# Staged transformer: linear, softmax and causal attention, router and expert layers

A Trainium2 kernel in raw Bass, and a series of changes to it. Each change is traced through the code, then its result is given.

The kernel holds 2048 tokens of 128 features in SBUF and runs a series of stages, each with its own semaphores that are cleared before an all-engine barrier. In the softmax stage every step handles one weight group and batch as 16 units of one head and one query tile: the tensor engine makes scores, transposes and value products, the vector engine takes maxima and reciprocals, the scalar engine exponentiates, and GPSIMD normalises. The causal stage has no softmax: the vector engine multiplies transposed scores by a table of decays or a triangle, and the tensor engine sums the value products of one head in a PSUM bank. Loops are pipelined, so each engine runs some units ahead or behind, and the next step's projections are made inside the current one. Counting semaphores, several of them with initial credits, order the reuse of PSUM banks and SBUF regions.

## The inputs

The reference program's inputs, by name, type and shape:

~~~text
L0_attn_x: float32 [4, 512, 128]
L0_attn_w_qkv: float32 [384, 128]
L0_attn_w_out: float32 [128, 128]
L0_attn_b_out: float32 [128]
L0_ffn_ln1_w: float32 [4, 128]
L0_ffn_ln2_w: float32 [4, 128]
L0_ffn_wq: float32 [4, 128, 1024]
L0_ffn_wk: float32 [4, 128, 256]
L0_ffn_wv: float32 [4, 128, 256]
L0_ffn_wo: float32 [4, 1024, 128]
L0_ffn_wr: float32 [4, 128, 8]
L0_ffn_wg: float32 [4, 8, 128, 256]
L0_ffn_wu: float32 [4, 8, 128, 256]
L0_ffn_wd: float32 [4, 8, 256, 128]
L1_attn_ln1_w: float32 [2, 128]
L1_attn_ln1_b: float32 [2, 128]
L1_attn_ln2_w: float32 [2, 128]
L1_attn_ln2_b: float32 [2, 128]
L1_attn_WQ: float32 [2, 8, 128, 16]
L1_attn_WK: float32 [2, 8, 128, 16]
L1_attn_WV: float32 [2, 8, 128, 16]
L1_attn_gn_w: float32 [2, 128]
L1_attn_gn_b: float32 [2, 128]
L1_attn_WG: float32 [2, 128, 128]
L1_attn_WO: float32 [2, 128, 128]
L1_attn_ffn_w1: float32 [2, 128, 512]
L1_attn_ffn_b1: float32 [2, 512]
L1_attn_ffn_w2: float32 [2, 512, 128]
L1_attn_ffn_b2: float32 [2, 128]
L1_ffn_W_A: float32 [8, 64, 128]
L1_ffn_W_B: float32 [8, 256, 64]
L1_ffn_W_up: float32 [8, 256, 128]
L1_ffn_W_down: float32 [8, 128, 256]
L2_attn_Wq: float32 [1024, 128]
L2_attn_Wk: float32 [1024, 128]
L2_attn_Wv: float32 [1024, 128]
L2_attn_Wo: float32 [128, 1024]
L2_attn_q_gamma: float32 [64]
L2_attn_q_beta: float32 [64]
L2_attn_k_gamma: float32 [64]
L2_attn_k_beta: float32 [64]
L2_ffn_Wq: float32 [128, 128]
L2_ffn_Wk: float32 [128, 128]
L2_ffn_Wv: float32 [128, 128]
L2_ffn_Wo: float32 [128, 128]
L2_ffn_bo: float32 [128]
L2_ffn_Wr: float32 [128, 8]
L2_ffn_We1: float32 [8, 128, 512]
L2_ffn_be1: float32 [8, 512]
L2_ffn_We2: float32 [8, 512, 128]
L2_ffn_be2: float32 [8, 128]
L2_ffn_ln1_g: float32 [128]
L2_ffn_ln1_b: float32 [128]
L2_ffn_ln2_g: float32 [128]
L2_ffn_ln2_b: float32 [128]
L3_attn_w_qkv: float32 [384, 128]
L3_attn_w_o: float32 [128, 128]
L3_ffn_weights: float32 [128, 128]
L3_ffn_scale: float32 [128]
L3_ffn_bias: float32 [128]
~~~

## The kernel

This version passes the check below. Parts that the changes do not touch are left out, as marked.

~~~python
import numpy as np
import concourse.bass as bass
from concourse import mybir
from contextlib import ExitStack, contextmanager, nullcontext
F32 = mybir.dt.float32
BF16 = mybir.dt.bfloat16
ACT = mybir.ActivationFunctionType
ALU = mybir.AluOpType
AX = mybir.AxisListType
B, S, D = 4, 512, 128
T = B * S
CH = 512
NC = T // CH
P = 128
L0_LAYERS, L1_LAYERS = 4, 2
class Memory:
    pass
@contextmanager
def stage(nc, names):
    with ExitStack() as held:
        sems = {n: held.enter_context(nc.semaphore(n)) for n in names.split()}
        with nc.Block() as block:
            yield block, sems
        for sem in sems.values():
            nc.gpsimd.sem_clear(sem)
        nc.all_engine_barrier()
class Chain:
    def __init__(self, eng, sem, per_round=0, round_=0):
        self.eng, self.sem, self.n, self.base = eng, sem, 0, round_ * per_round
        self.per_round = per_round
    def add(self, ins):
        ins.then_inc(self.sem, 1)
        self.n += 1
        return self.n
    def wait(self, n=None):
        self.eng.wait_ge(self.sem, self.base + (self.n if n is None else n))
    def link(self, ins):
        self.add(ins)
        self.wait()
    def close(self):
        assert self.n == self.per_round, (self.n, self.per_round)
def load_columns(nc, pairs):
    with stage(nc, "loaded") as (block, s):
        @block.sync
        def _(sp):
            for out, src in pairs:
                sp.dma_start(out, src).then_inc(s["loaded"], 16)
            sp.wait_ge(s["loaded"], 16 * len(pairs))
# ... lines 49 to 113 left out
def linear_attention_stage(nc, m, a):
    H, HD = 16, 8
    NT = S // P
# ... lines 117 to 126 left out
    with stage(nc, "q_ps kv_ps q_min q_exp k_min k_exp q_done k_done v_step sums_ps sums_done "
# ... lines 128 to 156 left out
        def _(act):
            nc.scalar.preload_act_table_set("natural_log_exp_and_others")
            for b in range(B):
                act.wait_ge(s["q_min"], b + 1)
                nc.scalar.activation(qe, qe, ACT.Exp).then_inc(s["q_exp"], 1)
                act.wait_ge(s["k_min"], b + 1)
                nc.scalar.activation(ke, ke, ACT.Exp).then_inc(s["k_exp"], 1)
        @block.vector
        def _(dve):
            step = Chain(dve, s["v_step"])
            kps = m.psum[:, 1:3, :].rearrange("p g (t n) -> p (g t) n", t=2)
            for b in range(B):
# ... lines 169 to 173 left out
                nc.vector.tensor_scalar(ke, kps[:, :, 0:128], 0.0, None, ALU.min).then_inc(s["k_min"], 1)
                nc.vector.tensor_copy(kv[:, 0:NT, 128:256], kps[:, :, 128:256])
                dve.wait_ge(s["q_exp"], b + 1)
                nc.vector.scalar_tensor_tensor(q, m.psum[:, 0, :], 0.0, qe, ALU.max, ALU.add).then_inc(s["q_done"], 1)
                dve.wait_ge(s["k_exp"], b + 1)
                nc.vector.scalar_tensor_tensor(kv[:, 0:NT, 0:128], kps[:, :, 0:128], 0.0, ke, ALU.max, ALU.add)\
                    .then_inc(s["k_done"], 1)
                dve.wait_ge(s["sums_ps"], b + 1)
# ... lines 182 to 188 left out
                nc.vector.tensor_tensor(o, m.psum[:, 6, :], rden, ALU.mult).then_inc(s["o_done"], 1)
                dve.wait_ge(s["y_ps"], b + 1)
                nc.vector.scalar_tensor_tensor(m.s[:, b * CH:(b + 1) * CH], m.psum[:, 7, :], bo,
                                               m.x[:, b * CH:(b + 1) * CH], ALU.add, ALU.add)
class SoftmaxShape:
    def __init__(self, rows, stacks, causal, rope, q_scale, y_scale):
        self.rows, self.stacks, self.causal, self.rope = rows, stacks, causal, rope
        self.q_scale, self.y_scale = q_scale, y_scale
        self.per_stack = P // rows
        self.v_cols = rows if rope else P
        at = 0
        self.at = {}
        for name, width in (("k", P), ("kr", P * rope), ("q", P * stacks), ("qr", P * stacks * rope),
                            ("v", self.v_cols), ("wo", P * stacks)):
            self.at[name] = at
            at += width
        self.cols = at
GROUPS = 4
UNITS = 16
def softmax_attention_stage(nc, m, sh, weights, first_group):
    NT = S // P
    tiles = lambda u: (u % NT + 1) if sh.causal else NT
    head = lambda u: u // NT
    stack = lambda u: head(u) // sh.per_stack
    rows = lambda u: slice(head(u) % sh.per_stack * sh.rows, (head(u) % sh.per_stack + 1) * sh.rows)
    per_stack_units = sh.per_stack * NT
    PROJ = sh.stacks + 2
    V_STEPS = (1 + sh.stacks) * (1 if sh.rope else 0)
    T_BANK, O_BANK, W_BANK = 3, 5, 6
    steps = GROUPS * B
    FREE = 4
    TL, VL = 3, 4
    PROJ_AT = [8, 10, 12, 14][-PROJ:]
    def col(slot, name, k=0, width=P):
        return m.w[:, slot, sh.at[name] + k * P:sh.at[name] + k * P + width]
    hb = lambda slot: m.hb[:, slot, :]
    kT = lambda slot: m.tmp1[:, slot * CH:(slot + 1) * CH]
    qT = lambda slot, k: m.tmp2[:, (2 * slot + k) * CH:(2 * slot + k + 1) * CH]
    v = lambda slot: m.tmp1[:, 1024 + slot * CH:1024 + slot * CH + NT * sh.v_cols].rearrange("p (t n) -> p t n", t=NT)
    ropes = lambda i: m.tmp3[:, i * CH:(i + 1) * CH]
    oT = lambda k: m.tmp4[:, k * CH:(k + 1) * CH]
    pT = lambda u: m.tmp4[:, 1024 + u % 2 * CH:1024 + u % 2 * CH + tiles(u) * P]
    bank = lambda u: u % 3 if u < UNITS - 1 else 1
    s_before = lambda u: next(d for d in range(1, UNITS) if bank((u - d) % UNITS) == bank(u))
    scores_ps = lambda u: m.psum[:, bank(u), 0:tiles(u) * P]
    p = lambda u: m.p[:, u % 4, 0:tiles(u) * P]
    neg_max, row_sum, row_inv = m.small[:, 0:16], m.small[:, 16:32], m.small[:, 32:48]
    with stage(nc, "loaded0 loaded1 proj_ps proj_done s_ready max_ready exp_done inv_ready p_ready t_ready "
                   "pt_by_act pt_by_dve pv_done o_done y_ready y_done v_step") as (block, s):
        loaded = (s["loaded0"], s["loaded1"])
        def unit_of(n, j):
            return (n, j) if j < UNITS else (n + 1, j - UNITS)
        def wait_pt(eng, n, u):
            eng.wait_ge((s["pt_by_act"], s["pt_by_dve"])[u % 2], n * (UNITS // 2) + u // 2 + 1 + FREE)
        @block.sync
        def _(sp):
            def load(g, b, slot):
                sp.dma_start(m.w[:, slot, 0:sh.cols], weights[bass.ds(first_group + g, 1)].rearrange("o p n -> p (o n)"))\
                    .then_inc(loaded[slot], 16)
                sp.dma_start(hb(slot), m.h[:, bass.ds(b * CH, CH)]).then_inc(loaded[slot], 16)
# ... lines 249 to 260 left out
        def _(pe):
            def project(n, r, slot, k):
                if k == 0:
                    pe.wait_ge(loaded[slot], 32 * r + 32)
                    if not isinstance(n, int):
                        pe.wait_ge(s["y_done"], n)
                else:
                    pe.wait_ge(s["proj_done"], PROJ * n + k)
                if k == PROJ - 1:
                    for t in range(NT):
                        last = nc.tensor.matmul(m.psum[:, W_BANK, t * sh.v_cols:(t + 1) * sh.v_cols],
                                                hb(slot)[:, t * P:(t + 1) * P],
                                                col(slot, "v", width=sh.v_cols), start=True, stop=True)
                else:
                    a, b = ("k", 0) if k == 0 else ("q", k - 1)
                    last = nc.tensor.matmul(m.psum[:, W_BANK, :], col(slot, a, b), hb(slot), start=True, stop=True)
                    if sh.rope:
                        last = nc.tensor.matmul(m.psum[:, W_BANK + 1, :], col(slot, a + "r", b), hb(slot),
                                                start=True, stop=True)
                last.then_inc(s["proj_ps"], 1)
            def scores(n, u, slot):
                if u == 0:
                    pe.wait_ge(s["proj_done"], PROJ * n + PROJ)
                pe.wait_ge(s["exp_done"], UNITS * n + u - s_before(u) + 1 + FREE)
                out, w = scores_ps(u), tiles(u) * P
                last = nc.tensor.matmul(out, qT(slot, stack(u))[rows(u), u % NT * P:(u % NT + 1) * P],
                                        kT(slot)[rows(u), 0:w], start=True, stop=not sh.causal)
                if sh.causal:
                    last = nc.tensor.matmul(out[:, w - P:w], m.ident_bf[:], m.causal_bf[:], start=False, stop=True)
                last.then_inc(s["s_ready"], 1)
            def transposes(n, u):
                pe.wait_ge(s["p_ready"], UNITS * n + u + 1)
                pe.wait_ge((s["pt_by_act"], s["pt_by_dve"])[u % 2], n * (UNITS // 2) + u // 2 + FREE)
                for t in range(tiles(u)):
                    last = nc.tensor.transpose(m.psum[:, T_BANK + u % 2, t * P:(t + 1) * P],
                                               p(u)[:, t * P:(t + 1) * P], m.ident[:])
                last.then_inc(s["t_ready"], 1)
            def values(n, u, slot):
                if u % per_stack_units == 0:
                    pe.wait_ge(s["o_done"], sh.stacks * n + stack(u) + 1)
                wait_pt(pe, n, u)
                c = slice(0, sh.rows) if sh.rope else rows(u)
                for t in range(tiles(u)):
                    last = nc.tensor.matmul(m.psum[rows(u), O_BANK, u % NT * P:(u % NT + 1) * P],
                                            v(slot)[:, t, c], pT(u)[:, t * P:(t + 1) * P],
                                            start=t == 0, stop=t == tiles(u) - 1)
                last.then_inc(s["pv_done"], 1)
            for k in range(PROJ):
                project(0, 0, 0, k)
            for j in range(VL):
                scores(0, j, 0)
                if j >= TL:
                    transposes(0, j - TL)
            with pe.Fori(0, steps // 2) as r:
                for slot in range(2):
                    n = 2 * r + slot
                    for j in range(VL, UNITS + VL):
                        n_j, u = unit_of(n, j)
                        scores(n_j, u, slot if j < UNITS else 1 - slot)
                        transposes(*unit_of(n, j - TL))
                        values(n, j - VL, slot)
# ... lines 322 to 329 left out
        def _(act):
            nc.scalar.preload_act_table_set("natural_log_exp_and_others")
            def exponential(n, u):
                act.wait_ge(s["max_ready"], UNITS * n + u + 1)
                act.wait_ge(s["t_ready"], UNITS * n + u - 3 + FREE)
                nc.scalar.activation(p(u), scores_ps(u), ACT.Exp,
                                     bias=neg_max[:, u:u + 1], accum_out=row_sum[:, u:u + 1])\
                    .then_inc(s["exp_done"], 1)
            def evacuate(n, u):
                act.wait_ge(s["t_ready"], UNITS * n + u + 1 + FREE)
                act.wait_ge(s["pv_done"], UNITS * n + u - 1 + FREE)
                nc.scalar.copy(pT(u), m.psum[:, T_BANK + u % 2, 0:tiles(u) * P]).then_inc(s["pt_by_act"], 1)
            act.sem_inc(s["exp_done"], FREE)
            act.sem_inc(s["pt_by_act"], FREE)
            for j in range(VL):
                exponential(0, j)
                if j >= TL and (j - TL) % 2 == 0:
                    evacuate(0, j - TL)
            with act.Fori(0, steps // 2) as r:
                for slot in range(2):
                    n = 2 * r + slot
                    for j in range(VL, UNITS + VL):
                        exponential(*unit_of(n, j))
                        if (j - TL) % 2 == 0:
                            evacuate(*unit_of(n, j - TL))
        @block.gpsimd
        def _(pool):
            def normalise(n, u):
                pool.wait_ge(s["inv_ready"], UNITS * n + u + 1)
                nc.gpsimd.tensor_tensor(p(u), p(u), row_inv[:, u:u + 1].to_broadcast([P, tiles(u) * P]), ALU.mult)\
                    .then_inc(s["p_ready"], 1)
            for j in range(VL - 1):
                normalise(0, j)
            with pool.Fori(0, steps // 2) as r:
                for slot in range(2):
                    for j in range(VL - 1, UNITS + VL - 1):
                        normalise(*unit_of(2 * r + slot, j))
        @block.vector
        def _(dve):
            w0, w1 = m.psum[:, W_BANK, :], m.psum[:, W_BANK + 1, :]
            def projected(n, slot, k, chain):
                dve.wait_ge(s["proj_ps"], PROJ * n + k + 1)
                if k == PROJ - 1:
                    last = nc.vector.tensor_copy(v(slot), w0[:, 0:NT * sh.v_cols].rearrange("p (t n) -> p t n", t=NT))
                elif sh.rope:
                    out, tab = (kT(slot), 0) if k == 0 else (qT(slot, k - 1), 2)
                    nc.vector.tensor_tensor(out, w0, ropes(tab), ALU.mult)
                    chain.link(nc.vector.tensor_tensor(m.rot[:], w1, ropes(tab + 1), ALU.mult))
# ... lines 378 to 380 left out
                else:
                    last = nc.vector.tensor_scalar(qT(slot, k - 1), w0, sh.q_scale, None, ALU.mult)
                last.then_inc(s["proj_done"], 1)
            def maximum(n, u):
                dve.wait_ge(s["s_ready"], UNITS * n + u + 1)
                nc.vector.tensor_reduce(neg_max[:, u:u + 1], scores_ps(u), AX.X, ALU.max, negate=True)\
                    .then_inc(s["max_ready"], 1)
            def inverse(n, u):
                dve.wait_ge(s["exp_done"], UNITS * n + u + 1 + FREE)
                nc.vector.reciprocal(row_inv[:, u:u + 1], row_sum[:, u:u + 1]).then_inc(s["inv_ready"], 1)
            def evacuate(n, u):
                dve.wait_ge(s["t_ready"], UNITS * n + u + 1 + FREE)
                dve.wait_ge(s["pv_done"], UNITS * n + u - 1 + FREE)
                nc.vector.tensor_copy(pT(u), m.psum[:, T_BANK + u % 2, 0:tiles(u) * P]).then_inc(s["pt_by_dve"], 1)
            def step(r, slot, b):
                n = 2 * r + slot
                chain = Chain(dve, s["v_step"], V_STEPS, n + 1)
                for j in range(VL, UNITS + VL):
                    maximum(*unit_of(n, j))
                    inverse(*unit_of(n, j - 1))
                    if (j - TL) % 2 == 1:
                        evacuate(*unit_of(n, j - TL))
                    if j - 1 in PROJ_AT:
                        projected(n + 1, 1 - slot, PROJ_AT.index(j - 1), chain)
                    last = j == UNITS + VL - 1
                    if (j - VL) % per_stack_units == 0 and j > VL or last:
                        u = UNITS - 1 if last else j - VL - 1
                        dve.wait_ge(s["pv_done"], UNITS * n + u + 1 + FREE)
                        if stack(u) == 0:
                            dve.wait_ge(s["y_ready"], n + 1)
                        nc.vector.tensor_copy(oT(stack(u)), m.psum[:, O_BANK, :]).then_inc(s["o_done"], 1)
                dve.wait_ge(s["y_ready"], n + 1 + 1)
                xb = m.x[:, bass.ds(b * CH, CH)]
                nc.vector.scalar_tensor_tensor(xb, w0, sh.y_scale, xb, ALU.mult, ALU.add).then_inc(s["y_done"], 1)
                dve.wait_ge(s["y_done"], n + 2)
                chain.close()
            for name, credit in (("o_done", 1), ("y_done", 1), ("y_ready", 1), ("t_ready", FREE), ("pv_done", FREE),
                                 ("pt_by_dve", FREE)):
                dve.sem_inc(s[name], credit)
            chain = Chain(dve, s["v_step"], V_STEPS)
# ... lines 421 to 432 left out
NE, NT_ALL = 8, T // P
def router_stage(nc, m, kind, weights, scratch):
# ... lines 435 to 443 left out
    with stage(nc, "logits squared sums root top exps probs comb comb_t comb_s stored v_step a_step") as (block, s):
# ... lines 445 to 475 left out
        def _(dve):
# ... lines 477 to 486 left out
            def best(src, largest, onehot):
                link(nc.vector.tensor_reduce(largest, src, AX.X, ALU.max))
                link(nc.vector.tensor_tensor(eq, src, over_e(largest), ALU.is_ge))
                link(nc.vector.tensor_tensor(cand, eq, iota, ALU.mult))
                link(nc.vector.tensor_reduce(first, cand, AX.X, ALU.min))
                link(nc.vector.tensor_tensor(onehot, cand, over_e(first), ALU.is_equal))
# ... lines 493 to 513 left out
            dve.wait_ge(s["comb_t"], 1)
            nc.vector.tensor_copy(m.big[:, 896:1024], m.psum[:, 4, 0:128]).then_inc(s["comb_s"], 1)
        @block.sync
        def _(sp):
            sp.wait_ge(s["comb_s"], 1)
            sp.dma_start(scratch.rearrange("e (t k) -> (e t) k", k=P), m.big[:, 896:1024]).then_inc(s["stored"], 16)
            sp.wait_ge(s["stored"], 16)
class ExpertShape:
# ... lines 522 to 533 left out
def experts_stage(nc, m, sh, weights, first, scratch):
    FT, LAG = sh.tiles, 2
    U = NC * FT
    PAIRS = 2 if sh.kind == "lowrank" else 3
    gelu, low = sh.kind in ("gelu", "ffn"), sh.kind == "lowrank"
    single = sh.kind == "ffn"
    SLOTS = 1 if single else 2
# ... lines 541 to 552 left out
    with stage(nc, "loaded0 loaded1 low_ps low_done gu_ps act_done h_done y_mm y_done acc_done") as (block, s):
        loaded = (s["loaded0"], s["loaded1"])
        @block.sync
        def _(sp):
            def load(e, slot):
                sp.dma_start(m.w[:, slot, 0:sh.cols], weights[bass.ds(first + e, 1)].rearrange("o p n -> p (o n)"))\
                    .then_inc(loaded[slot], 16)
                if single:
                    return
                sp.dma_start(m.gates[:, slot, :], scratch[bass.ds(e, 1)].to_broadcast([P, T])).then_inc(loaded[slot], 16)
            for slot in range(SLOTS):
                load(slot, slot)
# ... lines 565 to 576 left out
                    def low_rank(c):
                        if c >= 2:
                            pe.wait_ge(s["low_done"], NC * e + c - 1)
                        nc.tensor.matmul(low_bank(c), w(slot, "a", width=64), h(c), start=True, stop=True)\
                            .then_inc(s["low_ps"], 1)
# ... lines 582 to 624 left out
        def _(dve):
            dve.sem_inc(s["y_done"], 1)
            dve.sem_inc(s["acc_done"], 1)
            with rounds(dve) as r:
                for slot in range(SLOTS):
                    e = 2 * r + slot
                    def low_copy(c):
                        dve.wait_ge(s["low_ps"], NC * e + c + 1)
                        if c >= 2:
                            dve.wait_ge(s["gu_ps"], U * e + (c - 1) * FT)
                        nc.vector.tensor_copy(low_sb(c), low_bank(c)).then_inc(s["low_done"], 1)
                    for k in range(U + LAG):
# ... lines 637 to 647 left out
                        if j >= 0 and j % FT == FT - 1:
# ... lines 649 to 655 left out
                            if single:
                                last = nc.vector.tensor_scalar(part(c), y_bank(c), w(slot, "b2", width=1), None, ALU.add)
                            elif gelu:
                                last = nc.vector.scalar_tensor_tensor(part(c), y_bank(c), w(slot, "b2", width=1), gate,
                                                                      ALU.add, ALU.mult)
                            else:
                                last = nc.vector.tensor_tensor(part(c), y_bank(c), gate, ALU.mult)
                            last.then_inc(s["y_done"], 1)
        @block.gpsimd
        def _(pool):
            with rounds(pool) as r:
                for slot in range(SLOTS):
                    e = 2 * r + slot
                    for c in range(NC):
                        pool.wait_ge(s["y_done"], NC * e + c + 2)
                        acc = m.x[:, c * CH:(c + 1) * CH]
                        nc.gpsimd.tensor_tensor(acc, acc, part(c), ALU.add).then_inc(s["acc_done"], 1)
class CausalShape:
    def __init__(self, retention):
        self.retention = retention
        self.rows = 32 if retention else 64
        self.heads = P // self.rows
        self.groups = 2 if retention else 8
        names = "q qr k kr v wg wo" if retention else "q k v wo"
        self.at = {n: i * P for i, n in enumerate(names.split())}
        self.early = self.at["wo"]
        self.cols = len(self.at) * P + (2 if retention else 0)
def causal_attention_stage(nc, m, sh, weights, first_group, decays=None):
    NT, HEADS, G, ret = S // P, sh.heads, sh.groups, sh.retention
    U = HEADS * NT
    width = lambda u: (NT - u % NT) * P
    rows = lambda u: slice(u // NT * sh.rows, (u // NT + 1) * sh.rows)
    BANKS, O_BANK, STAT_BANK = 2, 3, 4 if ret else 6
    QK_BANK, V_BANK = (6, 6) if ret else (4, 2)
    LAG, FREE = 2, 4
    NORMS = 1 if ret else 2
    PROJ = 3 if ret else 2
    heads_of = lambda t: t.rearrange("p (h n) -> p h n", n=64)
    V_STEPS = 4
    steps = G * B
    late_load = 32 if ret else 16
    col = lambda slot, name: m.w[:, slot, sh.at[name]:sh.at[name] + P]
    wo = lambda slot: m.late[:, slot, 0:P]
    norm_column = lambda slot, i: m.late[:, slot, P + i:P + i + 1]
    hb = lambda slot: m.hb[:, slot, :]
    part = lambda t, i: t[:, i * CH:(i + 1) * CH]
    qT, kT = (lambda slot: part(m.tmp1, slot)), (lambda slot: part(m.tmp1, 2 + slot))
    v = lambda slot: part(m.tmp2, slot).rearrange("p (t n) -> p t n", t=NT)
    oT, gate = m.oT[:], lambda slot: part(m.tmp2, 2 + slot)
    sT = lambda u: m.p[:, u % 4, 0:width(u)]
    sq, rstd = (lambda i: part(m.tmp3, i)), (lambda i: part(m.tmp3, 2 + i))
    stat_ps = lambda i: m.psum[:, STAT_BANK + i, :]
    s_bank = lambda u: m.psum[:, u % BANKS, 0:width(u)]
    FRONT = {3: "q", 5: "k", 7: "v", 9: "gate"} if ret else {2: "qk", 3: "v", 5: "variances"}
    xpos = lambda i: part(m.tmp4, i)
    table = lambda slot, u: (m.gates[:, slot, u // NT * CH:u // NT * CH + width(u)] if ret
                             else m.tri[:, 0:width(u)])
    qk_ps = (m.psum[:, QK_BANK, :], m.psum[:, QK_BANK + 1, :])
    block_mean = m.block16 if ret else m.block64
    with stage(nc, "early0 early1 late0 late1 weights_centred proj_ps proj_done raw_ready mean_ps centred squared var_ps log_ready rstd_ready "
                   "normed s_ready s_done pv_done o_done gate_ps gate_done y_ready y_done v_step") as (block, s):
        early, late = (s["early0"], s["early1"]), (s["late0"], s["late1"])
        @block.sync
        def _(sp):
            packed = lambda g, c: weights[bass.ds(first_group + g, 1)][:, :, c].rearrange("o p n -> p (o n)")
            def load_early(g, b, slot):
                sp.dma_start(m.w[:, slot, 0:sh.early], packed(g, slice(0, sh.early))).then_inc(early[slot], 16)
                sp.dma_start(hb(slot), m.h[:, bass.ds(b * CH, CH)]).then_inc(early[slot], 16)
            def load_late(g, slot):
                sp.dma_start(m.late[:, slot, 0:sh.cols - sh.early], packed(g, slice(sh.early, sh.cols)))\
                    .then_inc(late[slot], 16)
                if ret:
                    sp.dma_start(m.gates[:, slot, :], decays[bass.ds(g, 1)].rearrange("o p n -> p (o n)"))\
                        .then_inc(late[slot], 16)
            for slot in range(2):
                load_early(0, slot, slot)
                load_late(0, slot)
            sp.wait_ge(s["proj_done"], PROJ)
            if ret:
                sp.wait_ge(s["gate_ps"], 1)
            load_early(0, 2, 0)
# ... lines 737 to 748 left out
        def unit_of(n, j):
            return (n, j) if j < U else (n + 1, j - U)
        @block.tensor
        def _(pe):
            def mean(n, i, raw):
                pe.wait_ge(s["raw_ready"], NORMS * n + i + 1)
                nc.tensor.matmul(stat_ps(i), block_mean, raw, start=True, stop=True).then_inc(s["mean_ps"], 1)
            def variance(n, i):
                pe.wait_ge(s["squared"], NORMS * n + i + 1)
                nc.tensor.matmul(stat_ps(i), block_mean, sq(i), start=True, stop=True).then_inc(s["var_ps"], 1)
            def front(n, r, slot, what):
                if what in ("q", "qk"):
                    if ret:
                        pe.wait_ge(early[slot], 32 * r + 32)
                    else:
                        pe.wait_ge(s["weights_centred"], n + 1)
                        if not isinstance(n, int):
                            pe.wait_ge(s["normed"], NORMS * n)
                    if not isinstance(n, int):
                        pe.wait_ge(s["y_done"], n)
                        if ret:
                            pe.wait_ge(s["gate_done"], n)
                if what in ("q", "k", "qk"):
                    if what == "k":
                        pe.wait_ge(s["proj_done"], PROJ * n + 1)
                    for bank, name in enumerate({"q": ("q", "qr"), "k": ("k", "kr"), "qk": ("q", "k")}[what]):
                        last = nc.tensor.matmul(m.psum[:, QK_BANK + bank, :], col(slot, name), hb(slot),
                                                start=True, stop=True)
                    last.then_inc(s["proj_ps"], 1)
                elif what == "v":
                    if ret:
                        pe.wait_ge(s["proj_done"], PROJ * n + PROJ - 1)
                    for t in range(NT):
                        last = nc.tensor.matmul(m.psum[:, V_BANK, t * P:(t + 1) * P], hb(slot)[:, t * P:(t + 1) * P],
                                                col(slot, "v"), start=True, stop=True)
                    last.then_inc(s["proj_ps"], 1)
                elif what == "gate":
                    nc.tensor.matmul(m.psum[:, QK_BANK + 1, :], col(slot, "wg"), hb(slot), start=True, stop=True)\
                        .then_inc(s["gate_ps"], 1)
                else:
                    for i in range(2):
                        variance(n, i)
            def scores(n, u, slot):
                if u == 0:
                    pe.wait_ge(s["proj_done"], PROJ * n + PROJ)
                    if not ret:
                        pe.wait_ge(s["normed"], NORMS * n + NORMS)
                pe.wait_ge(s["s_done"], U * n + u - BANKS + 1 + FREE)
                t = u % NT
                nc.tensor.matmul(s_bank(u), kT(slot)[rows(u), t * P:(t + 1) * P],
                                 qT(slot)[rows(u), t * P:CH], start=True, stop=True).then_inc(s["s_ready"], 1)
            def values(n, u, slot):
                if u == 0:
                    pe.wait_ge(s["o_done"], n + 1)
                pe.wait_ge(s["s_done"], U * n + u + 1 + FREE)
                t = u % NT
                nc.tensor.matmul(m.psum[rows(u), O_BANK, t * P:CH], v(slot)[:, t, rows(u)], sT(u),
                                 start=t == 0, stop=t == NT - 1).then_inc(s["pv_done"], 1)
            for what in FRONT.values():
                front(0, 0, 0, what)
            for j in range(LAG):
                scores(0, j, 0)
            with pe.Fori(0, steps // 2) as r:
                for slot in range(2):
                    n = 2 * r + slot
                    for j in range(LAG, U + LAG):
                        scores(*unit_of(n, j), slot if j < U else 1 - slot)
                        values(n, j - LAG, slot)
                        if j in FRONT:
                            front(n + 1, r + slot, 1 - slot, FRONT[j])
                    if ret:
                        mean(n, 0, oT)
                        variance(n, 0)
# ... lines 822 to 828 left out
        def _(act):
            nc.scalar.preload_act_table_set("natural_log_exp_and_others")
            def norms(n, which, xs):
                for i, x in zip(which, xs):
                    if ret:
                        act.wait_ge(s["centred"], NORMS * n + i + 1)
                    elif i == 0:
                        act.wait_ge(s["proj_ps"], PROJ * n + 1)
                    nc.scalar.activation(sq(i), x, ACT.Square).then_inc(s["squared"], 1)
                for i in which:
                    act.wait_ge(s["var_ps"], NORMS * n + i + 1)
                    if not isinstance(n, int):
                        act.wait_ge(s["normed"], NORMS * n)
                    nc.scalar.activation(rstd(i), stat_ps(i), ACT.Ln, bias=m.eps5).then_inc(s["log_ready"], 1)
                    act.wait_ge(s["log_ready"], NORMS * n + i + 1)
                    nc.scalar.activation(rstd(i), rstd(i), ACT.Exp, scale=-0.5).then_inc(s["rstd_ready"], 1)
            def silu(n, slot):
                act.wait_ge(s["gate_ps"], n + 1)
                nc.scalar.activation(gate(slot), m.psum[:, QK_BANK + 1, :], ACT.Silu).then_inc(s["gate_done"], 1)
            if ret:
                silu(0, 0)
            else:
                norms(0, (0, 1), qk_ps)
            with act.Fori(0, steps // 2) as r:
                for slot in range(2):
                    n = 2 * r + slot
                    if ret:
                        silu(n + 1, 1 - slot)
                        act.wait_ge(s["s_ready"], U * n + 1)
                        norms(n, (0,), (oT,))
                    else:
                        norms(n + 1, (0, 1), qk_ps)
        @block.vector
        def _(dve):
            w0, w1 = m.psum[:, QK_BANK, :], m.psum[:, QK_BANK + 1, :]
            out_ps = m.psum[:, V_BANK, :]
            def centre(n, i, x):
                dve.wait_ge(s["mean_ps"], NORMS * n + i + 1)
                nc.vector.tensor_tensor(x, x, stat_ps(i), ALU.subtract).then_inc(s["centred"], 1)
            def scale(n, i, src, x, weight, bias, chain, slot):
                dve.wait_ge(s["rstd_ready"], NORMS * n + i + 1)
                chain.link(nc.vector.tensor_tensor(x, src, rstd(i), ALU.mult))
                last = nc.vector.tensor_scalar(x, x, weight, bias, ALU.mult, ALU.add)
                if ret:
                    chain.link(last)
                    last = nc.vector.tensor_tensor(x, x, gate(slot), ALU.mult)
                last.then_inc(s["normed"], 1)
            def front(n, r, slot, what, chain):
                if what in ("q", "k"):
                    i = "qk".index(what)
                    out = (qT(slot), kT(slot))[i]
                    dve.wait_ge(s["proj_ps"], PROJ * n + i + 1)
                    nc.vector.tensor_tensor(out, w0, xpos(2 * i), ALU.mult)
                    chain.link(nc.vector.tensor_tensor(m.rot[:], w1, xpos(2 * i + 1), ALU.mult))
                    nc.vector.tensor_tensor(out, out, m.rot[:], ALU.add).then_inc(s["proj_done"], 1)
                elif what == "qk":
                    dve.wait_ge(early[slot], 32 * r + 32)
                    w = heads_of(m.w[:, slot, 0:2 * P])
                    sums = m.small[:, 0:4]
                    chain.link(nc.vector.tensor_reduce(sums, w, AX.X, ALU.add))
                    chain.link(nc.vector.tensor_scalar(sums, sums, 1.0 / 64, None, ALU.mult))
                    nc.vector.tensor_tensor(w, w, sums.rearrange("p (h o) -> p h o", o=1).to_broadcast([P, 4, 64]),
                                            ALU.subtract).then_inc(s["weights_centred"], 1)
                elif what == "v":
                    dve.wait_ge(s["proj_ps"], PROJ * n + PROJ)
                    nc.vector.tensor_copy(v(slot), out_ps.rearrange("p (t n) -> p t n", t=NT))\
                        .then_inc(s["proj_done"], 1 if ret else 2)
                elif what == "variances":
                    for i, x in enumerate((qT(slot), kT(slot))):
                        scale(n, i, qk_ps[i], x, m.cols[:, 8 + 2 * i:9 + 2 * i], m.cols[:, 9 + 2 * i:10 + 2 * i], chain, slot)
            def weigh(n, r, u, slot):
                if ret and u == 0:
                    dve.wait_ge(late[slot], late_load * r + late_load)
                dve.wait_ge(s["s_ready"], U * n + u + 1)
                dve.wait_ge(s["pv_done"], U * n + u - 3 + FREE)
                nc.vector.tensor_tensor(sT(u), s_bank(u), table(slot, u), ALU.mult).then_inc(s["s_done"], 1)
            def step(r, slot, b):
                n = 2 * r + slot
                chain = Chain(dve, s["v_step"], V_STEPS, n + 1)
                for j in range(LAG, U + LAG):
                    if j in FRONT and FRONT[j] == "qk":
                        front(n + 1, r + slot, 1 - slot, "qk", chain)
                    if j - 1 in FRONT and FRONT[j - 1] != "qk":
                        front(n + 1, r + slot, 1 - slot, FRONT[j - 1], chain)
                    n_j, u = unit_of(n, j)
                    weigh(n_j, r if j < U else r + slot, u, slot if j < U else 1 - slot)
                dve.wait_ge(s["pv_done"], U * n + U + FREE)
                nc.vector.tensor_copy(oT, m.psum[:, O_BANK, :]).then_inc(s["o_done"], 1)
                if ret:
                    dve.wait_ge(s["o_done"], n + 2)
                    dve.sem_inc(s["raw_ready"], 1)
                    centre(n, 0, oT)
                    dve.wait_ge(s["gate_done"], n + 1)
                    dve.wait_ge(s["centred"], n + 1)
                    scale(n, 0, oT, oT, norm_column(slot, 0), norm_column(slot, 1), chain, slot)
                dve.wait_ge(s["y_ready"], n + 1)
                xb = m.x[:, bass.ds(b * CH, CH)]
                nc.vector.tensor_tensor(xb, out_ps, xb, ALU.add).then_inc(s["y_done"], 1)
                dve.wait_ge(s["y_done"], n + 2)
                chain.close()
            dve.sem_inc(s["o_done"], 1)
            dve.sem_inc(s["y_done"], 1)
            for name in ("s_done", "pv_done"):
                dve.sem_inc(s[name], FREE)
            chain = Chain(dve, s["v_step"], V_STEPS)
# ... lines 934 to 951 left out
        def _(pe):
            pe.wait_ge(s["signs"], 1)
            for c in range(NC):
                nc.tensor.matmul(m.psum[:, c, :], w, x(c), start=True, stop=True).then_inc(s["y_ps"], 1)
# ... lines 956 to 966 left out
def build(nc, a, first=1, stages=99):
    with ExitStack() as held:
        def sb(name, shape, dt=F32):
            return held.enter_context(nc.sbuf_tensor(name, shape, dt))
# ... lines 971 to 987 left out
        m.psum = held.enter_context(nc.psum_tensor("psum", [P, 8, CH], F32))
# ... lines 989 to 993 left out
        scratch = nc.dram_tensor("gates_by_expert", [NE, T], F32, kind="Internal").ap()
# ... lines 995 to 997 left out
            def _(dve):
                nc.vector.tensor_copy(m.ident_bf[:], m.ident[:])
                nc.vector.tensor_copy(m.causal_bf[:], part("causal"))
# ... lines 1001 to 1056 left out
            def _(sp):
                sp.dma_start(a["out"], m.x[:]).then_inc(s["stored"], 16)
                sp.wait_ge(s["stored"], 16)
CONST_PARTS = [("mean_w", 128), ("ones", 128), ("ident", 128), ("block8", 128), ("eps5", 1), ("eps6", 1), ("iota8", 8),
               ("block16", 128), ("block64", 128), ("tri", 512), ("causal", 128)]
CONST_AT = {n: sum(w for _, w in CONST_PARTS[:i]) for i, (n, _) in enumerate(CONST_PARTS)}
CONST_COLS = sum(w for _, w in CONST_PARTS)
def constants():
    i = np.arange(P)
    parts = {
# ... lines 1067 to 1072 left out
        "iota8": np.tile(np.arange(8.0) - 8, (P, 1)),
# ... lines 1074 to 1076 left out
def layout(i):
    return {
# ... lines 1079 to 1088 left out
        "l2a_qk": columns(*(np.tile(i["L2_attn_" + n], 2) for n in ("q_gamma", "q_beta", "k_gamma", "k_beta"))),
# ... lines 1090 to 1101 left out
def rows_to_columns(w):
    w = w.reshape(*w.shape[:-2], -1, P, w.shape[-1])
    return np.moveaxis(w, -3, -2).reshape(*w.shape[:-3], P, -1)
def l0f_attention_weights(i):
    L, HD = L0_LAYERS, 64
# ... lines 1107 to 1118 left out
def l0f_rope_tables():
    d = np.arange(P) % 64
    inv = (1.0 / np.float32(10000.0) ** (np.arange(0, 64, 2, dtype=np.float32) / np.float32(64))).astype(np.float32)
    ang = (np.arange(S, dtype=np.float32)[None, :] * inv[d % 32][:, None]).astype(np.float32)
    cos, sin = np.cos(ang), np.sin(ang) * np.where(d < 32, -1, 1)[:, None]
    return np.concatenate([cos, sin, cos / 8, sin / 8], 1).astype(np.float32)
def pad_heads(w, heads, head_dim, rows):
    w = w.reshape(*w.shape[:-1], heads, head_dim)
    w = np.concatenate([w, np.zeros((*w.shape[:-1], rows - head_dim), w.dtype)], -1)
    w = w.reshape(*w.shape[:-2], heads * rows // P, P)
    return np.moveaxis(w, -2, 0)
def padded_attention_weights(wq, wk, wv, wo):
    k, q, v = (pad_heads(w, 16, 8, 32) for w in (wk, wq, wv))
    o = np.moveaxis(pad_heads(wo.T, 16, 8, 32), -1, -2)
    out = np.concatenate([k, q, v, o], 2)
    return np.concatenate([out, out[:1]], 0)
def retention_weights(i):
    L = L1_LAYERS
# ... lines 1137 to 1145 left out
def xpos_tables():
# ... lines 1147 to 1153 left out
    for t, sg in ((cos * scale, 1), (sin * scale, sign), (cos / scale, 1), (sin / scale, sign)):
        t = (np.repeat(t, 2, axis=-1).astype(np.float32) * sg).T
        out.append(np.tile(np.concatenate([t, np.zeros((16, S))], 0), (4, 1)))
    return np.concatenate(out, 1).astype(np.float32)
def decay_tables():
    gammas = 1.0 - np.exp(np.linspace(np.log(1.0 / 32), np.log(1.0 / 64), 8))
    diff = (np.arange(S)[None, :] - np.arange(P)[:, None]).astype(np.float64)
    d = np.where(diff >= 0, gammas[:, None, None] ** np.maximum(diff, 0), 0.0)
    d = d.reshape(2, 4, P, S).transpose(0, 2, 1, 3).reshape(2, P, 4 * S).astype(np.float32)
    return np.concatenate([d, d[:1]], 0)
def l2_attention_weights(i):
    split = lambda w: w.T.reshape(D, 8, P).transpose(1, 0, 2)
    wo = i["L2_attn_Wo"].T.reshape(8, P, D)
    out = np.concatenate([split(i["L2_attn_Wq"]), split(i["L2_attn_Wk"]), split(i["L2_attn_Wv"]), wo], 2)
    return np.concatenate([out, out[:1]], 0)
def columns(*vectors):
    return np.stack([np.asarray(v).reshape(P) for v in vectors], 1)
def l1f_weights(i):
    swap = lambda w: w.transpose(0, 2, 1)
    wb = swap(i["L1_ffn_W_B"])
    wb = np.concatenate([wb, np.zeros_like(wb)], 1)
    return np.concatenate([swap(i["L1_ffn_W_A"]), wb, swap(i["L1_ffn_W_up"]),
                           rows_to_columns(swap(i["L1_ffn_W_down"]))], 2)
def biased(w1, w2, b1, b2):
    return np.concatenate([w1, rows_to_columns(w2), b1.reshape(-1, 4, P).transpose(0, 2, 1), b2[:, :, None]], 2)
STAGES = 99
FIRST = 1
def kernel(**inputs):
# ... lines 1182 to 1186 left out
    for name, value in layout(given).items():
        value = np.ascontiguousarray(value)
        arrays[name + "_dram"] = value
        args[name] = nc.dram_tensor(name + "_dram", value.shape, mybir.dt.from_np(value.dtype),
                                    kind="ExternalInput").ap()
    args["out"] = nc.dram_tensor("out_dram", [P, T], F32, kind="ExternalOutput").ap()
# ... lines 1193 to 1196 left out
~~~

## The check

Each version is built for the chip and then run in the instruction-level simulator with its race detector on. The run must end, and the outputs must be finite and agree with the reference within bounds. A version can fail by a data race (a PSUM bank conflict among them), a semaphore race, a deadlock, NaN or inf, wrong values, a read of memory that it has not written, or a refusal by the build. The simulator fills memory that was never written with NaN and refuses most reads of bytes that still belong to an earlier tile.

## Change 1, to the kernel above

~~~diff
--- before.py
+++ after.py
@@ -195,6 +195,7 @@
         self.rows, self.stacks, self.causal, self.rope = rows, stacks, causal, rope
         self.q_scale, self.y_scale = q_scale, y_scale
         self.per_stack = P // rows
+        self.side_by_side = self.per_stack
         self.v_cols = rows if rope else P
         at = 0
         self.at = {}
@@ -207,8 +208,10 @@
 UNITS = 16
 def softmax_attention_stage(nc, m, sh, weights, first_group):
     NT = S // P
-    tiles = lambda u: (u % NT + 1) if sh.causal else NT
-    head = lambda u: u // NT
+    tiles = lambda u: (tile(u) + 1) if sh.causal else NT
+    C = sh.side_by_side
+    head = lambda u: u // (C * NT) * C + u % C
+    tile = lambda u: u % (C * NT) // C
     stack = lambda u: head(u) // sh.per_stack
     rows = lambda u: slice(head(u) % sh.per_stack * sh.rows, (head(u) % sh.per_stack + 1) * sh.rows)
     per_stack_units = sh.per_stack * NT
@@ -216,7 +219,7 @@
     V_STEPS = (1 + sh.stacks) * (1 if sh.rope else 0)
     T_BANK, O_BANK, W_BANK = 3, 5, 6
     steps = GROUPS * B
-    FREE = 4
+    FREE = 8
     TL, VL = 3, 4
     PROJ_AT = [8, 10, 12, 14][-PROJ:]
     def col(slot, name, k=0, width=P):
@@ -227,7 +230,7 @@
     v = lambda slot: m.tmp1[:, 1024 + slot * CH:1024 + slot * CH + NT * sh.v_cols].rearrange("p (t n) -> p t n", t=NT)
     ropes = lambda i: m.tmp3[:, i * CH:(i + 1) * CH]
     oT = lambda k: m.tmp4[:, k * CH:(k + 1) * CH]
-    pT = lambda u: m.tmp4[:, 1024 + u % 2 * CH:1024 + u % 2 * CH + tiles(u) * P]
+    pT = lambda u: m.gates[:, u % (2 * C) // 4, u % 4 * CH:u % 4 * CH + tiles(u) * P]
     bank = lambda u: u % 3 if u < UNITS - 1 else 1
     s_before = lambda u: next(d for d in range(1, UNITS) if bank((u - d) % UNITS) == bank(u))
     scores_ps = lambda u: m.psum[:, bank(u), 0:tiles(u) * P]
@@ -283,7 +286,7 @@
                     pe.wait_ge(s["proj_done"], PROJ * n + PROJ)
                 pe.wait_ge(s["exp_done"], UNITS * n + u - s_before(u) + 1 + FREE)
                 out, w = scores_ps(u), tiles(u) * P
-                last = nc.tensor.matmul(out, qT(slot, stack(u))[rows(u), u % NT * P:(u % NT + 1) * P],
+                last = nc.tensor.matmul(out, qT(slot, stack(u))[rows(u), tile(u) * P:(tile(u) + 1) * P],
                                         kT(slot)[rows(u), 0:w], start=True, stop=not sh.causal)
                 if sh.causal:
                     last = nc.tensor.matmul(out[:, w - P:w], m.ident_bf[:], m.causal_bf[:], start=False, stop=True)
@@ -296,15 +299,20 @@
                                                p(u)[:, t * P:(t + 1) * P], m.ident[:])
                 last.then_inc(s["t_ready"], 1)
             def values(n, u, slot):
-                if u % per_stack_units == 0:
+                if (u + 1) % C:
+                    return
+                units = range(u + 1 - C, u + 1)
+                if units[0] % per_stack_units == 0:
                     pe.wait_ge(s["o_done"], sh.stacks * n + stack(u) + 1)
-                wait_pt(pe, n, u)
-                c = slice(0, sh.rows) if sh.rope else rows(u)
+                for i in units[-2:]:
+                    wait_pt(pe, n, i)
                 for t in range(tiles(u)):
-                    last = nc.tensor.matmul(m.psum[rows(u), O_BANK, u % NT * P:(u % NT + 1) * P],
-                                            v(slot)[:, t, c], pT(u)[:, t * P:(t + 1) * P],
-                                            start=t == 0, stop=t == tiles(u) - 1)
-                last.then_inc(s["pv_done"], 1)
+                    for i in units:
+                        c = slice(0, sh.rows) if sh.rope else rows(i)
+                        last = nc.tensor.matmul(m.psum[rows(i), O_BANK, tile(i) * P:(tile(i) + 1) * P],
+                                                v(slot)[:, t, c], pT(i)[:, t * P:(t + 1) * P],
+                                                start=t == 0, stop=t == tiles(i) - 1)
+                last.then_inc(s["pv_done"], C)
             for k in range(PROJ):
                 project(0, 0, 0, k)
             for j in range(VL):
@@ -337,7 +345,7 @@
                     .then_inc(s["exp_done"], 1)
             def evacuate(n, u):
                 act.wait_ge(s["t_ready"], UNITS * n + u + 1 + FREE)
-                act.wait_ge(s["pv_done"], UNITS * n + u - 1 + FREE)
+                act.wait_ge(s["pv_done"], UNITS * n + u - 2 * C + 1 + FREE)
                 nc.scalar.copy(pT(u), m.psum[:, T_BANK + u % 2, 0:tiles(u) * P]).then_inc(s["pt_by_act"], 1)
             act.sem_inc(s["exp_done"], FREE)
             act.sem_inc(s["pt_by_act"], FREE)
@@ -390,7 +398,7 @@
                 nc.vector.reciprocal(row_inv[:, u:u + 1], row_sum[:, u:u + 1]).then_inc(s["inv_ready"], 1)
             def evacuate(n, u):
                 dve.wait_ge(s["t_ready"], UNITS * n + u + 1 + FREE)
-                dve.wait_ge(s["pv_done"], UNITS * n + u - 1 + FREE)
+                dve.wait_ge(s["pv_done"], UNITS * n + u - 2 * C + 1 + FREE)
                 nc.vector.tensor_copy(pT(u), m.psum[:, T_BANK + u % 2, 0:tiles(u) * P]).then_inc(s["pt_by_dve"], 1)
             def step(r, slot, b):
                 n = 2 * r + slot
~~~

The softmax stage now takes C heads of a tile side by side, moves pT into 2 * C regions of m.gates, raises FREE to 8, and has values issue C units' products together. Two things are to be checked: whether each pT region is rewritten only after pv_done covers its last read, and whether interleaved start=t == 0 matmuls leave the other heads' partial sums in O_BANK intact.

`pT` picks its region by `u % (2 * C)`, eight regions for C = 4 and four for C = 2, so unit u overwrites what unit u - 2C left. Both `evacuate` functions wait for `UNITS * n + u - 2 * C + 1 + FREE`. `pv_done` starts at 8 and rises by C on a group's last matmul, so the wait passes only when the group holding u - 2C is finished; the Trainium skill's PSUM page states that matmuls complete in program order. That group ends by unit u - C - 1, issued at j = u - C + 3, ahead of u's transposes at j = u + 3, so the wait can be met.

The units of a group share `tile(i)`, hence columns, while `rows(i)` gives each its own 32 or 64 partitions, which are whole quadrants. By the same page a first matmul clears bits only in the bank and quadrants it writes. One head's t = 0 matmul therefore leaves the other heads' bits set, and their later t add. In its own quadrants only bits are cleared, so finished tiles keep their data.

Verdict: it passes the check.

Result: the version passed the check.

## Change 2, to the kernel above

~~~diff
--- before.py
+++ after.py
@@ -195,6 +195,7 @@
         self.rows, self.stacks, self.causal, self.rope = rows, stacks, causal, rope
         self.q_scale, self.y_scale = q_scale, y_scale
         self.per_stack = P // rows
+        self.side_by_side = self.per_stack
         self.v_cols = rows if rope else P
         at = 0
         self.at = {}
@@ -207,8 +208,10 @@
 UNITS = 16
 def softmax_attention_stage(nc, m, sh, weights, first_group):
     NT = S // P
-    tiles = lambda u: (u % NT + 1) if sh.causal else NT
-    head = lambda u: u // NT
+    tiles = lambda u: (tile(u) + 1) if sh.causal else NT
+    C = sh.side_by_side
+    head = lambda u: u // (C * NT) * C + u % C
+    tile = lambda u: u % (C * NT) // C
     stack = lambda u: head(u) // sh.per_stack
     rows = lambda u: slice(head(u) % sh.per_stack * sh.rows, (head(u) % sh.per_stack + 1) * sh.rows)
     per_stack_units = sh.per_stack * NT
@@ -216,7 +219,7 @@
     V_STEPS = (1 + sh.stacks) * (1 if sh.rope else 0)
     T_BANK, O_BANK, W_BANK = 3, 5, 6
     steps = GROUPS * B
-    FREE = 4
+    FREE = 8
     TL, VL = 3, 4
     PROJ_AT = [8, 10, 12, 14][-PROJ:]
     def col(slot, name, k=0, width=P):
@@ -227,7 +230,7 @@
     v = lambda slot: m.tmp1[:, 1024 + slot * CH:1024 + slot * CH + NT * sh.v_cols].rearrange("p (t n) -> p t n", t=NT)
     ropes = lambda i: m.tmp3[:, i * CH:(i + 1) * CH]
     oT = lambda k: m.tmp4[:, k * CH:(k + 1) * CH]
-    pT = lambda u: m.tmp4[:, 1024 + u % 2 * CH:1024 + u % 2 * CH + tiles(u) * P]
+    pT = lambda u: m.gates[:, u % (2 * C) // 4, u % 4 * CH:u % 4 * CH + tiles(u) * P]
     bank = lambda u: u % 3 if u < UNITS - 1 else 1
     s_before = lambda u: next(d for d in range(1, UNITS) if bank((u - d) % UNITS) == bank(u))
     scores_ps = lambda u: m.psum[:, bank(u), 0:tiles(u) * P]
@@ -283,7 +286,7 @@
                     pe.wait_ge(s["proj_done"], PROJ * n + PROJ)
                 pe.wait_ge(s["exp_done"], UNITS * n + u - s_before(u) + 1 + FREE)
                 out, w = scores_ps(u), tiles(u) * P
-                last = nc.tensor.matmul(out, qT(slot, stack(u))[rows(u), u % NT * P:(u % NT + 1) * P],
+                last = nc.tensor.matmul(out, qT(slot, stack(u))[rows(u), tile(u) * P:(tile(u) + 1) * P],
                                         kT(slot)[rows(u), 0:w], start=True, stop=not sh.causal)
                 if sh.causal:
                     last = nc.tensor.matmul(out[:, w - P:w], m.ident_bf[:], m.causal_bf[:], start=False, stop=True)
@@ -337,7 +340,7 @@
                     .then_inc(s["exp_done"], 1)
             def evacuate(n, u):
                 act.wait_ge(s["t_ready"], UNITS * n + u + 1 + FREE)
-                act.wait_ge(s["pv_done"], UNITS * n + u - 1 + FREE)
+                act.wait_ge(s["pv_done"], UNITS * n + u - 2 * C + 1 + FREE)
                 nc.scalar.copy(pT(u), m.psum[:, T_BANK + u % 2, 0:tiles(u) * P]).then_inc(s["pt_by_act"], 1)
             act.sem_inc(s["exp_done"], FREE)
             act.sem_inc(s["pt_by_act"], FREE)
@@ -390,7 +393,7 @@
                 nc.vector.reciprocal(row_inv[:, u:u + 1], row_sum[:, u:u + 1]).then_inc(s["inv_ready"], 1)
             def evacuate(n, u):
                 dve.wait_ge(s["t_ready"], UNITS * n + u + 1 + FREE)
-                dve.wait_ge(s["pv_done"], UNITS * n + u - 1 + FREE)
+                dve.wait_ge(s["pv_done"], UNITS * n + u - 2 * C + 1 + FREE)
                 nc.vector.tensor_copy(pT(u), m.psum[:, T_BANK + u % 2, 0:tiles(u) * P]).then_inc(s["pt_by_dve"], 1)
             def step(r, slot, b):
                 n = 2 * r + slot
~~~

The softmax stage now orders its units through new head and tile functions, C heads per tile, moves pT into 2 * C regions of m.gates, raises FREE to 8, and adjusts the pv_done waits in evacuate. Two things are to be checked: whether each pT region is rewritten only after pv_done covers its last read, and whether values writes every unit's product to its own tile's columns of O_BANK.

`pT` repeats after 2 * C units, eight for C = 4 and four for C = 2. `values` adds 1 to `pv_done` per unit above 8 credits, and `evacuate` waits for `UNITS * n + u - 2 * C + 1 + FREE`, which is unit u - 2C finished. No region is overwritten under its reader.

`scores` takes queries from `tile(u) * P`, so unit u's product belongs in the columns of `tile(u)`. `values` writes `m.psum[rows(u), O_BANK, u % NT * P:(u % NT + 1) * P]`. With C = 4 the head is u % 4 and the tile u // 4. Units 0, 4, 8 and 12 are head 0's query tiles 0 to 3, and all four write partitions 0 to 31, columns 0 to 127. Each opens with `start=t == 0`, so each replaces the one before: tile 3 ends where tile 0 belongs, and head 0's columns 128 to 511 receive nothing. With C = 2, unit 2 is tile 1 but writes block 2.

The copy to `oT` takes all 512 columns, so the output projection works on misplaced products and stale data.

Verdict: it gives wrong values.

Result: the version gave wrong values.

~~~text
output 0 (4, 512, 128): relative error 1.387e+00 (under 2e-2 is asked for); farthest at (1, 131, 60): 2.5282974243164062 for -4.608493328094482
~~~

## Change 3, on top of change 1

~~~diff
--- before.py
+++ after.py
@@ -691,11 +691,15 @@
 def causal_attention_stage(nc, m, sh, weights, first_group, decays=None):
     NT, HEADS, G, ret = S // P, sh.heads, sh.groups, sh.retention
     U = HEADS * NT
-    width = lambda u: (NT - u % NT) * P
-    rows = lambda u: slice(u // NT * sh.rows, (u // NT + 1) * sh.rows)
-    BANKS, O_BANK, STAT_BANK = 2, 3, 4 if ret else 6
+    C = HEADS
+    head = lambda u: u % C
+    tile = (lambda u: u // C) if ret else (lambda u: (0, 3, 1, 2)[u // C])
+    width = lambda u: (NT - tile(u)) * P
+    rows = lambda u: slice(head(u) * sh.rows, (head(u) + 1) * sh.rows)
+    BANKS, O_BANK, STAT_BANK = (4 if ret else 2), 3, 4 if ret else 6
+    S_BANKS = (0, 1, 2, 5)[:BANKS]
     QK_BANK, V_BANK = (6, 6) if ret else (4, 2)
-    LAG, FREE = 2, 4
+    LAG, FREE = (4 if ret else 2), 8
     NORMS = 1 if ret else 2
     PROJ = 3 if ret else 2
     heads_of = lambda t: t.rearrange("p (h n) -> p h n", n=64)
@@ -710,13 +714,14 @@
     qT, kT = (lambda slot: part(m.tmp1, slot)), (lambda slot: part(m.tmp1, 2 + slot))
     v = lambda slot: part(m.tmp2, slot).rearrange("p (t n) -> p t n", t=NT)
     oT, gate = m.oT[:], lambda slot: part(m.tmp2, 2 + slot)
-    sT = lambda u: m.p[:, u % 4, 0:width(u)]
+    sT_at = lambda u: (m.p[:, u % 4, :], part(m.big, u % 4))[u % (2 * C) // 4]
+    sT = lambda u: sT_at(u)[:, 0:width(u)]
     sq, rstd = (lambda i: part(m.tmp3, i)), (lambda i: part(m.tmp3, 2 + i))
     stat_ps = lambda i: m.psum[:, STAT_BANK + i, :]
-    s_bank = lambda u: m.psum[:, u % BANKS, 0:width(u)]
-    FRONT = {3: "q", 5: "k", 7: "v", 9: "gate"} if ret else {2: "qk", 3: "v", 5: "variances"}
+    s_bank = lambda u: m.psum[:, S_BANKS[u % BANKS], 0:width(u)]
+    FRONT = {4: "q", 6: "k", 8: "v", 10: "gate"} if ret else {2: "qk", 3: "v", 5: "variances"}
     xpos = lambda i: part(m.tmp4, i)
-    table = lambda slot, u: (m.gates[:, slot, u // NT * CH:u // NT * CH + width(u)] if ret
+    table = lambda slot, u: (part(m.gates[:, slot, :], head(u))[:, 0:width(u)] if ret
                              else m.tri[:, 0:width(u)])
     qk_ps = (m.psum[:, QK_BANK, :], m.psum[:, QK_BANK + 1, :])
     block_mean = m.block16 if ret else m.block64
@@ -802,16 +807,20 @@
                     if not ret:
                         pe.wait_ge(s["normed"], NORMS * n + NORMS)
                 pe.wait_ge(s["s_done"], U * n + u - BANKS + 1 + FREE)
-                t = u % NT
+                t = tile(u)
                 nc.tensor.matmul(s_bank(u), kT(slot)[rows(u), t * P:(t + 1) * P],
                                  qT(slot)[rows(u), t * P:CH], start=True, stop=True).then_inc(s["s_ready"], 1)
             def values(n, u, slot):
-                if u == 0:
+                if (u + 1) % C:
+                    return
+                if u == C - 1:
                     pe.wait_ge(s["o_done"], n + 1)
                 pe.wait_ge(s["s_done"], U * n + u + 1 + FREE)
-                t = u % NT
-                nc.tensor.matmul(m.psum[rows(u), O_BANK, t * P:CH], v(slot)[:, t, rows(u)], sT(u),
-                                 start=t == 0, stop=t == NT - 1).then_inc(s["pv_done"], 1)
+                t = tile(u)
+                for i in range(u + 1 - C, u + 1):
+                    last = nc.tensor.matmul(m.psum[rows(i), O_BANK, t * P:CH], v(slot)[:, t, rows(i)], sT(i),
+                                            start=u == C - 1, stop=u == U - 1)
+                last.then_inc(s["pv_done"], C)
             for what in FRONT.values():
                 front(0, 0, 0, what)
             for j in range(LAG):
@@ -862,7 +871,7 @@
                     n = 2 * r + slot
                     if ret:
                         silu(n + 1, 1 - slot)
-                        act.wait_ge(s["s_ready"], U * n + 1)
+                        nc.scalar.preload_act_table_set("natural_log_exp_and_others")
                         norms(n, (0,), (oT,))
                     else:
                         norms(n + 1, (0, 1), qk_ps)
@@ -908,7 +917,7 @@
                 if ret and u == 0:
                     dve.wait_ge(late[slot], late_load * r + late_load)
                 dve.wait_ge(s["s_ready"], U * n + u + 1)
-                dve.wait_ge(s["pv_done"], U * n + u - 3 + FREE)
+                dve.wait_ge(s["pv_done"], U * n + u - 2 * C + 1 + FREE)
                 nc.vector.tensor_tensor(sT(u), s_bank(u), table(slot, u), ALU.mult).then_inc(s["s_done"], 1)
             def step(r, slot, b):
                 n = 2 * r + slot
~~~

Causal attention now takes C heads per tile, groups the products in values, reorders tiles without retention, and gives retention four score banks, more sT buffers, a longer LAG and a table preload replacing an s_ready wait. Two things are to be checked: whether the start=u == C - 1 matmuls cover every O_BANK column later tiles add to, and whether S_BANKS stays disjoint from every other live PSUM bank.

In the first group u is C - 1 and `tile` gives 0 in both of its forms, so the matmuls with `start=u == C - 1` write `t * P:CH` as columns 0 to 511, once per head. Heads sit in 32 or 64 partitions, whole quadrants, and the Trainium skill's PSUM page limits a first matmul's clearing to the quadrants it writes. Every column's bit is then set for every head, so tiles 3, 1 and 2, starting at columns 384, 128 and 256, add in any order.

With retention the scores use banks 0, 1, 2 and 5, against `O_BANK` 3, `STAT_BANK` 4 and projections in 6 and 7. `NORMS` is 1, so only `stat_ps(0)` is used and bank 5 is free. Without it, scores keep 0 and 1, and the rest are 2 to 7.

`sT` has 2C regions; `weigh` awaits the group of unit u - 2C, which ends by u - C - 1 and is issued by j = u - 1, before `scores` for u. `norms` still awaits `centred` before reading `oT`.

Verdict: it passes the check.

Result: the version passed the check.

## Change 4, on top of change 3

~~~diff
--- before.py
+++ after.py
@@ -719,7 +719,7 @@
     sq, rstd = (lambda i: part(m.tmp3, i)), (lambda i: part(m.tmp3, 2 + i))
     stat_ps = lambda i: m.psum[:, STAT_BANK + i, :]
     s_bank = lambda u: m.psum[:, S_BANKS[u % BANKS], 0:width(u)]
-    FRONT = {4: "q", 6: "k", 8: "v", 10: "gate"} if ret else {2: "qk", 3: "v", 5: "variances"}
+    FRONT = {3: "q", 5: "k", 7: "v", 9: "gate"} if ret else {2: "qk", 3: "v", 5: "variances"}
     xpos = lambda i: part(m.tmp4, i)
     table = lambda slot, u: (part(m.gates[:, slot, :], head(u))[:, 0:width(u)] if ret
                              else m.tri[:, 0:width(u)])
~~~

For retention, the FRONT keys that place the q, k, v and gate projections of the next step move from 4, 6, 8 and 10 to 3, 5, 7 and 9. Two things are to be checked: whether gate's matmul writes QK_BANK + 1 only after the vector engine has read k's product there, and whether the tensor loop issues every projection whose proj_ps count the vector front awaits.

`gate` writes `QK_BANK + 1` behind `v` on the tensor queue, and `v` first waits for `proj_done` at `PROJ * n + PROJ - 1`. That count includes k, whose increment the vector engine makes after `chain.link` has waited for its read of `w1`. Bank reuse is ordered here.

With retention `LAG` is 4, so both loops run `for j in range(LAG, U + LAG)`, from j = 4. The tensor loop tests `if j in FRONT`, and key 3 is never reached: q of the next step is not issued, while k, v and gate are, at 5, 7 and 9. The vector loop tests `j - 1 in FRONT`, so at j = 4 it does enter `front` for q.

The prologue walks `FRONT.values()` and brings `proj_ps` and `proj_done` to 3. In step 0 the vector engine waits for `proj_ps` at 3 * 1 + 0 + 1 = 4. The tensor engine, at j = 5, reaches k, which waits for `proj_done` at 3 * 1 + 1 = 4 before its matmuls. The fourth `proj_done` can come only from the waiting vector front, and the fourth `proj_ps` only from the waiting k. Neither engine moves again.

Verdict: it deadlocks.

Result: the version deadlocked.

~~~text
DeadlockException: Deadlock detected!
simulate(): machine quiescent with 17 timeline(s) still parked — deadlock:
  Core 0: PE waits for DVE, DVE waits for PE.
  The program has branches, so an instruction said to be still to come may never run.
  Core 0: PE is stuck at I-3892 (Matmult, kernel.py:788): proj_done (Sem211) is 3 and must be >= 4. DVE I-4173 (TensorTensor, kernel.py:900) adds 1 on each pass of its loop, and DVE is stuck in that loop at I-4211; 14 more instructions would add to it.
  Core 0: DVE is stuck at I-4211 (TensorTensor, kernel.py:898): proj_ps (Sem210) is 3 and must be >= 4. PE I-3849 (Matmult, kernel.py:788) adds 1 on each pass of its loop, and PE is stuck in that loop at I-3892; 6 more instructions would add to it.
  Core 0: PL is stuck at I-4781 (EventSemaphore, just
~~~

## Change 5, on top of change 3

~~~diff
--- before.py
+++ after.py
@@ -692,14 +692,12 @@
     NT, HEADS, G, ret = S // P, sh.heads, sh.groups, sh.retention
     U = HEADS * NT
     C = HEADS
-    head = lambda u: u % C
-    tile = (lambda u: u // C) if ret else (lambda u: (0, 3, 1, 2)[u // C])
+    head, tile = (lambda u: u % C), (lambda u: u // C)
     width = lambda u: (NT - tile(u)) * P
     rows = lambda u: slice(head(u) * sh.rows, (head(u) + 1) * sh.rows)
-    BANKS, O_BANK, STAT_BANK = (4 if ret else 2), 3, 4 if ret else 6
-    S_BANKS = (0, 1, 2, 5)[:BANKS]
+    BANKS, O_BANK, STAT_BANK = 2, 3, 4 if ret else 6
     QK_BANK, V_BANK = (6, 6) if ret else (4, 2)
-    LAG, FREE = (4 if ret else 2), 8
+    LAG, FREE = 2, 8
     NORMS = 1 if ret else 2
     PROJ = 3 if ret else 2
     heads_of = lambda t: t.rearrange("p (h n) -> p h n", n=64)
@@ -718,8 +716,8 @@
     sT = lambda u: sT_at(u)[:, 0:width(u)]
     sq, rstd = (lambda i: part(m.tmp3, i)), (lambda i: part(m.tmp3, 2 + i))
     stat_ps = lambda i: m.psum[:, STAT_BANK + i, :]
-    s_bank = lambda u: m.psum[:, S_BANKS[u % BANKS], 0:width(u)]
-    FRONT = {4: "q", 6: "k", 8: "v", 10: "gate"} if ret else {2: "qk", 3: "v", 5: "variances"}
+    s_bank = lambda u: m.psum[:, u % BANKS, 0:width(u)]
+    FRONT = {3: "q", 5: "k", 7: "v", 9: "gate"} if ret else {2: "qk", 3: "v", 5: "variances"}
     xpos = lambda i: part(m.tmp4, i)
     table = lambda slot, u: (part(m.gates[:, slot, :], head(u))[:, 0:width(u)] if ret
                              else m.tri[:, 0:width(u)])
@@ -819,7 +817,7 @@
                 t = tile(u)
                 for i in range(u + 1 - C, u + 1):
                     last = nc.tensor.matmul(m.psum[rows(i), O_BANK, t * P:CH], v(slot)[:, t, rows(i)], sT(i),
-                                            start=u == C - 1, stop=u == U - 1)
+                                            start=t == 0, stop=t == NT - 1)
                 last.then_inc(s["pv_done"], C)
             for what in FRONT.values():
                 front(0, 0, 0, what)
@@ -871,7 +869,7 @@
                     n = 2 * r + slot
                     if ret:
                         silu(n + 1, 1 - slot)
-                        nc.scalar.preload_act_table_set("natural_log_exp_and_others")
+                        act.wait_ge(s["s_ready"], U * n + 1)
                         norms(n, (0,), (oT,))
                     else:
                         norms(n + 1, (0, 1), qk_ps)
~~~

Causal attention keeps C heads per tile but returns to ascending tiles, two score banks, LAG 2, the earlier FRONT keys, start=t == 0 and the s_ready wait before norms. Two things are to be checked: whether the s_done and pv_done waits can all be met when values issues C units together under LAG 2, and whether each head's first matmul covers every O_BANK column its later tiles add to.

The tensor loop at j issues `scores` for unit j, then `values` for j - 2. `scores` waits for `s_done` of unit j - 2, the same unit that closes a group in `values`, so grouping asks nothing later of the vector engine. `weigh` of u waits for `U * n + u - 2 * C + 1 + FREE`, met by 8 credits or by the group of u - 2C. That group ends by u - C - 1 and is issued by j = u - C + 1: u - 3 for four heads and u - 1 for two, always ahead of `scores` for u. The front keys begin at 3 and 2, and the loops at 2, so every projection is issued, and any whose product the vector engine reads is issued at least one trip before that read.

`tile` is u // C, so the first group has t = 0 and writes columns 0 to 511 with `start=t == 0`. Each head has its own 32 or 64 partitions, and the Trainium skill's PSUM page confines clearing to the quadrants written. Tiles 1, 2 and 3 add into `t * P:CH`, columns whose bits that head's first matmul has set.

Verdict: it passes the check.

Result: the version passed the check.
